# A change to a kernel

A Trainium2 kernel in raw Bass. Each change is traced through the code before it is run; then its result is given, and at the end why.

## The inputs

From the reference program:

~~~python
kernel_name = 'mk_conv_seq_d4_conv_nchw16_r4_045031'
~~~

The reference program's inputs, by name, type and shape:

~~~text
x: float32 [16, 16, 32, 32]
L0_conv_pn_g: float32 [1024]
L0_conv_pn_b: float32 [1024]
L0_conv_Wqk_p: float32 [1024, 2048]
L0_conv_Wv_p: float32 [1024, 1024]
L0_conv_conv_p_w: float32 [128, 1, 3, 3]
L0_conv_conv_p_b: float32 [128]
L0_conv_Wout_p: float32 [1024, 1024]
L0_conv_pln_g: float32 [1024]
L0_conv_pln_b: float32 [1024]
L0_conv_Wqk_w: float32 [1024, 2048]
L0_conv_wn_g: float32 [16384]
L0_conv_wn_b: float32 [16384]
L0_conv_Wv_w: float32 [16384, 1024]
L0_conv_conv_w_w: float32 [128, 1, 3, 3]
L0_conv_conv_w_b: float32 [128]
L0_conv_Wout_w: float32 [1024, 16384]
L1_conv_w1: float32 [16, 16, 3, 3]
L1_conv_b1: float32 [16]
L1_conv_w2: float32 [16, 16, 3, 3]
L1_conv_b2: float32 [16]
L2_conv_w1: float32 [16, 16, 3, 3]
L2_conv_b1: float32 [16]
L2_conv_w2: float32 [16, 16, 3, 3]
L2_conv_b2: float32 [16]
L3_conv_alpha_param: float32 []
L3_conv_beta_param: float32 []
~~~

## The kernel

This version passes the check below. Parts that the changes do not touch are left out, as marked.

~~~python
from contextlib import ExitStack
import concourse.bass as bass
from concourse import mybir
F32 = mybir.dt.float32
ALU = mybir.AluOpType
ACT = mybir.ActivationFunctionType
AX = mybir.AxisListType
P = 128
B, C, S = 16, 16, 32
HEADS = 8
PS = 8
PPW = S // PS
TOK = B * PPW * PPW
PD = PS * PS * C
WD = S * S * C
DH = PD // HEADS
KC = PD // P
TT = TOK // P
NBLK = TT * HEADS
BL = B // TT
G = 4
RG = S // G
WP = S + 2
ROWF = WP * B
ROW = S * B
NSLOT = 4
SLOTF = KC * 1024
HALFF = SLOTF // 2
QUARTERF = SLOTF // 4
PREFIX = ["q", "V0", "V1", "V2", "V3", "V4", "k", "V5", "V6", "V7", "v", "wq", "V8", "V9", "wk", "V10", "o",
          "V11", "V12", "V13", "V14", "V15"]
AFTER_Q = NSLOT + PREFIX.index("q")
NV = WD // P // KC
NO = WD // 1024
STEPS = 10
NCH = 4
CC = C // NCH
EARLY = 24
SLOTS = STEPS * NCH
LN_EPS, D_EPS, DT = 1e-5, 1e-6, 0.01
LN2 = 0.6931471805599453
NCONV = 4
WS = 2
EDGES = (0, 6, 12, 18, 24, 28, 32)
SLOTS_OF = tuple(e // WS for e in EDGES[1:])
WAVES = len(SLOTS_OF)
NPIECE = 4
QUAD = 32
def columns(w, layer):
    return (0 if w == 0 else EDGES[w] - 1 - layer), (S if w == WAVES - 1 else EDGES[w + 1] - 1 - layer)
CONV_INSIDE = {3: (0, 0), 4: (0, 1), 5: (0, 2), 6: (1, 0), 7: (1, 1), 8: (1, 2), 9: (2, 0), 10: (2, 1), 11: (2, 2),
               12: (3, 0), 13: (3, 2), 14: (4, 1), 15: (4, 3)}
CONV_AHEAD = {14: (4, 0)}
CONV_AFTER = {5: [(0, 3)], 8: [(1, 3)], 11: [(2, 3)], 12: [(3, 1)], 13: [(3, 3)], 14: [(4, 2)],
              15: [(5, layer) for layer in range(NCONV)]}
CONV_ORDER = [c for s_ in range(NO) for c in [d[s_] for d in (CONV_AHEAD, CONV_INSIDE) if s_ in d] + CONV_AFTER.get(s_, [])]
assert CONV_ORDER == [(w, layer) for w in range(WAVES) for layer in range(NCONV)]
def halo_rows(eng, copy, shifts, w, layer, source, waits, halo_sem):
    a_, b_ = columns(w, layer)
    src, halo = source
    at = slice(a_ * B, b_ * B)
    cols = lambda part, g0, g1, dw: src[part, g0:g1, a_ + dw:b_ + dw, :].rearrange("p g w b -> p g (w b)")
    for semaphore, count in waits:
        eng.wait_ge(semaphore, count)
    for dw in shifts:
        copy(halo[dw * QUAD:(dw + 1) * QUAD, 1:G, at], cols(slice(P - QUAD, P), 0, G - 1, dw)).then_inc(halo_sem, 1)
    for n, dw in enumerate(shifts):
        eng.wait_ge(halo_sem, (w * NCONV + layer) * 2 * len(shifts) + n + 1)
        copy(halo[dw * QUAD:dw * QUAD + C, 0:G - 1, at], cols(slice(0, C), 1, G, dw)).then_inc(halo_sem, 1)
def parts(x):
    return [(2, S)] if x < NCH - 1 else [(2, S // 2 + 1), (S // 2 + 1, S)]
def early_columns(half):
    return (EARLY, S) if half else (0, EARLY)
def conv_done(w, layer):
    return w * NCONV // 2 + layer // 2 + 1
PARAMS = [("pn_g", KC), ("pn_b", KC), ("pln_g", KC), ("pln_b", KC), ("wn_g", P), ("wn_b", P),
# ... lines 77 to 81 left out
    _at += _w
NPARAM = _at
UX = ((1, "SV"), (-1, "-SV"))
UY = ((0, "2DV"), (1, "DV"), (-1, "DV"))
UXY = ((2, "DS"), (1, "2DS"), (-1, "-2DS"), (-2, "-DS"))
UYY = ((0, "6DD"), (1, "4DD"), (-1, "4DD"), (2, "DD"), (-2, "DD"))
UXX = ((0, "-2SS"), (2, "SS"), (-2, "SS"))
MATS = ["SV", "-SV", "DV", "2DV", "SS", "-2SS", "DS", "2DS", "-2DS", "-DS", "DD", "4DD", "6DD"]
NF = (S - 2) * B
EDGE_BANK = (3, 4, 0, 1)
REST_BANK = (7, 7, 6, 5)
TURN0_BANK = {1: 0, 2: 2, 3: 4}
X3_AT = (2, 1, 3, 4)
MIXED, OUTER, STEP = 2, 3, 7
ONE, MINUS_TWO, ALPHA, BETA = range(2 * len(MATS), 2 * len(MATS) + 4)
NVM = (BETA + 1) * S
TURNS = NCH - 1
SEL = 2 * S - RG
class Slot:
    def __init__(self, k):
        self.k, self.q, self.live = k, k % 2, 1 <= k <= SLOTS
        self.i, self.c = (k - 1) // NCH, (k - 1) % NCH
        self.first = self.i == 0
def build(nc, x_patch, x_window, x_conv, params, wqk_p, wv_p, wout_p, wqk_w, wv_w, wout_w,
          conv_band, conv_halo, vmats, edge, select, image, out):
    with ExitStack() as ctx:
        def sb(name, cols):
            return ctx.enter_context(nc.sbuf_tensor(name, [P, cols], F32))
        def sem(name):
            return ctx.enter_context(nc.semaphore(name))
# ... lines 112 to 124 left out
        bank = ctx.enter_context(nc.psum_tensor("bank", [P, 8, 512], F32))
        def par(name):
            a, b = COL[name]
            return prm[:, a:b]
# ... lines 129 to 131 left out
        def quarter(k, n):
            return ring[:, (4 * (k % NSLOT) + n) * QUARTERF:(4 * (k % NSLOT) + n + 1) * QUARTERF].rearrange("p (k n) -> p k n", k=KC)
# ... lines 134 to 147 left out
        at = [0]
        def sm(cols):
            at[0] += cols
            return small[:, at[0] - cols:at[0]]
# ... lines 152 to 162 left out
        ld_patch, ld_prm, ld_win, ld_img = sem("ld_patch"), sem("ld_prm"), sem("ld_win"), sem("ld_img")
        ld_half = [sem(f"ld_half{r}") for r in range(2 * NSLOT)]
        ld_band, ld_vm, ld_edge, ld_sel = sem("ld_band"), sem("ld_vm"), sem("ld_edge"), sem("ld_sel")
        pe = {n: sem("pe_" + n) for n in (
            "slot_used", "patch_mean", "patch_var", "win_mean", "pool", "win_var", "pl_mean", "pl_var", "qkv",
            "scores", "vt", "pt", "attn", "out", "ds", "conv", "fld1", "fld2", "fldxy", "step", "hn", "edge", "chunk", "turn0")}
        ve = {n: sem("ve_" + n) for n in (
            "order", "consts", "patch_centred", "fl", "pool_sums", "win_sums", "win_centred", "win_sq_sums", "xw", "pl_sums",
            "pl_sq_sums", "pln", "negmax", "prob", "pf", "dsl", "stage", "conv", "bank_turn", "img",
            "clip1", "clipxy", "clip2", "slope", "outer", "khk", "khh", "u", "pad", "scales", "mats", "fin", "halo", "u_in", "band", "turn0")}
        ac = {n: sem("ac_" + n) for n in (
            "order", "patch_sq", "patch_std", "fl", "win_sq", "win_std", "pl_std", "qkv", "vt", "exp", "pt", "rows",
            "wwk", "wv", "conv", "p2", "sqr", "sqxy", "lnw", "psq", "w15", "ln", "invk", "invh", "low", "high", "x3",
            "halo", "u_in", "turn0")}
        po = {n: sem("po_" + n) for n in ("zero", "bandz", "padz", "cxy", "m", "num", "cross", "clip_k", "clip_h", "turnz")}
        st_image, ld_u = sem("st_image"), [sem(f"ld_u{c}") for c in range(NCH)]
        ld_turn = [[sem(f"ld_turn{t}_{c}") for c in range(NCH)] for t in range(1, NCH)]
        ld_last, st_out = [sem(f"ld_last{n}") for n in range(NPIECE)], sem("st_out")
        block = ctx.enter_context(nc.Block())
        CB = (RG + 2) * C
        bands = reg_c[:, 0:3 * NCONV * CB].rearrange("p (m n) -> p m n", n=CB)
        hmats = xw[:, 0:2 * NCONV * P].rearrange("p (m n) -> p m n", n=P)
        NB, NH = 3 * NCONV * 3 * C, NCONV * C
# ... lines 186 to 188 left out
        def halo_source(layer):
            return (xa4, halo_of[0]) if layer % 2 == 0 else (xb4, halo_of[1])
        def halo_waits(w, layer):
            if layer == 0:
                return [(ve["stage"], SLOTS_OF[w]), (po["zero"], 4)]
            before = ve if layer % 2 == 0 else ac
            return [(before["conv"], conv_done(w, layer - 1))]
        la = [0]
        def arena(cols):
            la[0] += cols
            return ring[:, la[0] - cols:la[0]]
        u = [reg_a[:, x * ROWF:(x + 1) * ROWF] for x in range(3)] + [reg_g[:, 0:ROWF]]
        u3 = lambda c: u[c].rearrange("p (w b) -> p w b", b=B)
        x3 = arena(NCH * ROW).rearrange("p (x n) -> p x n", x=NCH)
        edge_m = arena(P)
        dual = lambda cols: [arena(cols) for _ in range(2)]
        vm, sel = arena(NVM), arena(C * SEL)
        turned = arena(TURNS * NCH * ROWF).rearrange("p (t c n) -> p t c n", t=TURNS, c=NCH)
        u_in = lambda c: u[c][:, B:(S + 1) * B]
        u_half = lambda c, half: u[c][:, B + early_columns(half)[0] * B:B + early_columns(half)[1] * B]
        f01, f34, mix = dual(2 * NF), dual(2 * NF), dual(NF)
        p2, cxy, cross, mxy, sqm, num, slope, lnw = (dual(NF) for _ in range(8))
        ab, den, inv_h, kh = dual(2 * NF), dual(2 * NF), dual(NF), dual(2 * NF)
        clip_k, clip_h, low = dual(NF), dual(NF), dual(NF)
        assert la[0] <= NSLOT * SLOTF
        def bank_set(q):
            return 5 - 5 * q
        def rest_done(x):
            return {1: (ac["u_in"], 1), 3: (ac["u_in"], 2), 2: (ve["u_in"], 1), 0: (ve["u_in"], 2)}[x]
        def pair(q):
            return bank[:, bank_set(q):bank_set(q) + 2, 0:NF]
        def mat(n, quad):
            return vm[quad * QUAD:(quad + 1) * QUAD, n * S:(n + 1) * S]
        def half_ready(eng, k, h):
            eng.wait_ge(ld_half[2 * (k % NSLOT) + h], 16 * (k // NSLOT + 1 + (h == 1 and k % NSLOT == AFTER_Q % NSLOT and k >= AFTER_Q)))
        k1 = len(PREFIX)
        thin_kinds = [kind for kind in PREFIX if kind[0] in "Vw"]
        U_W = 2 * (max(thin_kinds.index("wq"), thin_kinds.index("wk")) + 1)
        U_V = 2 * len(thin_kinds)
        U_ALL = U_V + 2 * NO
        def released(k, h):
            kind = PREFIX[k] if k < k1 else None
            if kind in ("q", "k", "v"):
                return pe["qkv"], 4 * ("q", "k", "v").index(kind) + 2 * (h + 1)
            if kind == "o":
                return pe["out"], 2 * (h + 1)
            return pe["slot_used"], 2 * (thin_kinds.index(kind) if kind else len(thin_kinds) + k - k1) + h + 1
        @block.sync
        def _(sp):
# ... lines 238 to 272 left out
            sp.wait_ge(pe["slot_used"], U_ALL)
            sp.dma_start(vm[:, 0:ALPHA * S], vmats).then_inc(ld_vm, 16)
            sp.dma_start(sel, select).then_inc(ld_sel, 16)
            sp.dma_start(edge_m, edge).then_inc(ld_edge, 16)
            sp.wait_ge(po["padz"], 2)
            sp.wait_ge(ve["conv"], conv_done(WAVES - 2, NCONV - 1))
            to = image.rearrange("(c g r) n -> c g r n", c=C, g=G)
            for r in range(RG):
                sp.dma_start(to[:, :, r, :], xa4[r * C:(r + 1) * C, :, 1:1 + EARLY, :]).then_inc(st_image, 16)
            sp.wait_ge(st_image, 16 * RG)
            def early(x):
                sp.dma_start(u_half(x, 0), image[x * P:(x + 1) * P, :]).then_inc(ld_u[x], 16)
# ... lines 285 to 292 left out
            def turn(c):
                for t in range(1, NCH):
                    cut_ = QUAD * t
                    sp.dma_start(turned[cut_:P, t - 1, c, :], u[c][0:P - cut_, :]).then_inc(ld_turn[t - 1][c], 16)
                    sp.dma_start(turned[0:cut_, t - 1, c, :], u[c][P - cut_:P, :]).then_inc(ld_turn[t - 1][c], 16)
# ... lines 298 to 312 left out
        def _(te):
            def all_sum(dst, src, ready, value, signal):
                te.wait_ge(ready, value)
                te.matmul(dst, ones[:, :], src, start=True, stop=True).then_inc(pe[signal], 1)
# ... lines 317 to 347 left out
            def v_slot(s):
                k = PREFIX.index(f"V{s}")
                thin(k, lambda c: xw[:, (s * KC + c) * B:(s * KC + c) * B + 2 * B], 7, 0, s == 0, False)
            def keep_busy(times):
                for _ in range(times):
                    te.matmul(bank[:, 6, :], ones[:, :], prm[:, 0:512], start=True, stop=True)
# ... lines 354 to 369 left out
            def w_slot(kind):
                te.wait_ge(ve["pln"], 1)
                thin(PREFIX.index(kind), lambda c: pln[:, c * 2 * B:(c + 1) * 2 * B], 6, 256 * ("wq", "wk").index(kind), True, True)
# ... lines 373 to 441 left out
            te.matmul(bank[:, 3, 0:64], reg_b[:, 0:P], ident.rearrange("p (g b) -> p g b", g=G)[:, :, 0:B],
                      start=True, stop=True).then_inc(pe["ds"], 1)
            for n in range(11, NV):
                v_slot(n)
            def conv(w, layer):
# ... lines 447 to 460 left out
                for dw in range(3):
                    te.matmul(out_(0, G), bands[:, layer * 3 + dw, C:C + P], src[:, :, a_ + dw:b_ + dw, :],
                              start=(dw == 0), stop=False, skip_group_check=True)
                te.wait_ge(ac["halo"], 2 * (w * NCONV + layer + 1))
                te.wait_ge(ve["halo"], 4 * (w * NCONV + layer + 1))
                te.matmul(out_(0, G - 1), hmats[0:6 * C, layer, :], halo[0:6 * C, 0:G - 1, a_ * B:b_ * B],
                          start=False, stop=True, skip_group_check=True)
                te.matmul(out_(G - 1, G), hmats[0:6 * C, layer + NCONV, :], halo[0:6 * C, G - 1, a_ * B:b_ * B],
                          start=False, stop=True, skip_group_check=True).then_inc(pe["conv"], 1)
            for s_ in range(NO):
                i, m = s_ // NSLOT, s_ % NSLOT
                te.wait_ge(ve["bank_turn"], s_ + 1)
                if s_ == SLOTS_OF[0]:
                    te.wait_ge(ve["band"], 2 * G + 3)
                if s_ in CONV_AHEAD:
                    conv(*CONV_AHEAD[s_])
# ... lines 477 to 481 left out
            te.wait_ge(ve["conv"], conv_done(WAVES - 1, NCONV - 1))
            def chunk_rest(x, to, t):
                for g in range(G):
                    for j in range(CC):
                        from_ = (x * CC + j) * SEL + (G - 1 - g) * RG
                        at_ = slice(QUAD * ((j + t) % NCH), QUAD * ((j + t) % NCH + 1))
                        ins = te.matmul(bank[at_, to, 0:(S - EARLY) * B], sel[:, from_:from_ + S],
                                        xa4[:, g, 1 + EARLY:1 + S, :], start=(g == 0), stop=(g == G - 1), skip_group_check=True)
                return ins
            chunk_rest(1, REST_BANK[1], 0).then_inc(pe["chunk"], 1)
            for t in (2, 1, 3):
                chunk_rest(0, TURN0_BANK[t], t).then_inc(pe["turn0"], 1)
            def stencil(field, a, t, terms, n):
                off, m = terms[n]
                m = MATS.index(m) + (0 if a.first else len(MATS))
                whole = (u[a.c] if t == 0 else turned[:, t - 1, a.c, :]).rearrange("p (w b) -> p w b", b=B)
                for j in range(NCH):
                    at_ = slice(QUAD * ((j + t) % NCH), QUAD * ((j + t) % NCH + 1))
                    last = te.matmul(bank[QUAD * j:QUAD * (j + 1), field, 0:NF], mat(m, (j + t) % NCH), whole[at_, 2 + off:S + off, :],
                                     start=(n == 0), stop=(n == len(terms) - 1), skip_group_check=True)
                return last
            def add(to, m, from_, start, stop):
                for j in range(NCH):
                    at_ = slice(QUAD * j, QUAD * (j + 1))
                    last = te.matmul(bank[at_, to, 0:NF], mat(m, j), from_[at_, :], start=start, stop=stop, skip_group_check=True)
                return last
            def slot_step(k):
                now, old, older = Slot(k), Slot(k - 1), Slot(k - 2)
                if old.live:
                    te.wait_ge(ld_turn[2][old.c], 32 * (old.i + 1))
                    if old.k == 1:
                        te.wait_ge(ve["turn0"], 2)
                    if old.k > 1:
                        te.wait_ge(ve["clip2"], old.k - 1)
                    stencil(OUTER + 1, old, 3, UYY, 0)
                    stencil(MIXED, old, 2, UXY, 2)
                    if old.k > 1:
                        te.wait_ge(ve["clip2"], old.k - 1)
                    stencil(OUTER, old, 1, UXX, 0)
                    stencil(MIXED, old, 2, UXY, 3).then_inc(pe["fldxy"], 1)
                if older.live:
                    te.wait_ge(ve["outer"], older.k)
                    add(bank_set(older.q) + 1, ONE, ab[older.q][:, 0:NF], True, False)
                if old.live:
# ... lines 526 to 531 left out
                if older.live:
                    te.wait_ge(po["cross"], older.k)
                    add(bank_set(older.q) + 1, MINUS_TWO, cross[older.q], False, True).then_inc(pe["hn"], 1)
                if old.live:
                    stencil(OUTER + 1, old, 3, UYY, 3)
                if now.live:
                    te.wait_ge(ld_turn[1][now.c], 32 * (now.i + 1))
                    if now.k == 1:
                        te.wait_ge(ve["turn0"], 1)
                    if now.k > 1:
                        te.wait_ge(ve["clipxy"], now.k - 1)
                    stencil(MIXED, now, 2, UXY, 0)
                if old.live:
# ... lines 545 to 551 left out
                if now.live:
                    stencil(MIXED, now, 2, UXY, 1)
                    te.wait_ge(ld_turn[0][now.c], 32 * (now.i + 1))
                    if now.k == 1:
                        te.wait_ge(ac["turn0"], 1)
                    if now.k > 2:
                        te.wait_ge(ve["khk"], now.k - 2)
                    if now.k == 2:
                        te.wait_ge(*rest_done(3))
                    stencil(bank_set(now.q), now, 1, UY, 0)
                if older.live:
                    te.wait_ge(po["clip_k"], older.k)
                    if older.k > 1:
                        te.wait_ge(ve["u"], older.k - 1)
                    add(STEP, ALPHA, clip_k[older.q], True, False)
                if now.live:
                    if now.k > 2:
                        te.wait_ge(ve["khh"], now.k - 2)
                    elif now.k == 2:
                        te.wait_ge(*rest_done(2))
                    stencil(bank_set(now.q) + 1, now, 2, UX, 0)
                    stencil(bank_set(now.q), now, 1, UY, 1)
                if older.live:
                    te.wait_ge(po["clip_h"], older.k)
                    add(STEP, BETA, clip_h[older.q], False, True).then_inc(pe["step"], 1)
                if now.live:
                    stencil(bank_set(now.q) + 1, now, 2, UX, 1)
                    stencil(bank_set(now.q), now, 1, UY, 2).then_inc(pe["fld1"], 1)
            te.wait_ge(ld_vm, 16)
            te.wait_ge(ve["mats"], 2)
            for k in range(1, SLOTS + 2):
                slot_step(k)
            te.wait_ge(ld_edge, 16)
            for x in range(NCH):
                if x == NCH - 1:
                    slot_step(SLOTS + 2)
                if x < 2:
                    te.wait_ge(ve["clip2"], SLOTS)
                else:
                    te.wait_ge(ve["khk"], SLOTS - 1)
                    te.wait_ge(ve["khh"], SLOTS - 1)
                te.wait_ge(ve["u"], SLOTS - NCH + x + 1)
                for n, (a_, b_) in enumerate(parts(x)):
                    te.matmul(bank[:, EDGE_BANK[x] + n, 0:(b_ - a_) * B], edge_m, u[x][:, a_ * B:b_ * B],
                              start=True, stop=True).then_inc(pe["edge"], 1)
        @block.vector
        def _(v):
            n_order = [0]
            def then(ins):
                n_order[0] += 1
                ins.then_inc(ve["order"], 1)
                v.wait_ge(ve["order"], n_order[0])
            def kb(row, k):
                return row.unsqueeze(1).to_broadcast([P, k, row.shape[1]])
# ... lines 606 to 660 left out
            for n in range(4):
# ... lines 662 to 664 left out
                then(v.scalar_tensor_tensor(prob[:, 4 * n:4 * n + 4, :],
                                            bank[:, n, :].rearrange("p (i k) -> p i k", k=P), DH ** -0.5,
                                            kb(par("mask"), 4), ALU.mult, ALU.add))
            v.tensor_reduce(negmax, prob, AX.X, ALU.max, negate=True).then_inc(ve["negmax"], 1)
            v.wait_ge(ac["vt"], 4)
            then(v.tensor_scalar(reg_g[:, :], reg_f[:, :], par("cp_w")[:, 4:5], par("cp_b"), ALU.mult, ALU.add))
# ... lines 671 to 725 left out
            then(v.tensor_scalar(reg_b[:, 0:64], ones[:, 0:64], ds[:, 0:1], None, ALU.mult))
            v.tensor_scalar(reg_b[:, 64:128], ones[:, 0:64], ds[:, 1:2], None, ALU.mult).then_inc(ve["dsl"], 1)
            v.wait_ge(pe["ds"], 1)
            for t in range(TT):
# ... lines 730 to 744 left out
            for n in range(2):
                taps = band_of[n].rearrange("p (m n) -> p m n", n=3 * C)
                for j in range(G):
                    q0, r = j * QUAD, 2 * j + n
                    o = bands[q0:q0 + QUAD, :, r * C:(r + 3) * C]
                    if n:
                        v.wait_ge(ve["band"], j + 1)
                        v.tensor_tensor(o, o, taps[q0:q0 + QUAD], ALU.add).then_inc(ve["band"], 1)
                    else:
                        v.tensor_copy(o, taps[q0:q0 + QUAD]).then_inc(ve["band"], 1)
            v.wait_ge(ac["wv"], 1)
            wv_s, w0, t1, t2 = (reg_b[:, 256 * n:256 * n + 256] for n in range(4))
# ... lines 757 to 767 left out
            for o, which in ((hmats[0:6 * C, 0:NCONV, P - C:P], "even"), (hmats[0:6 * C, 0:NCONV, 0:C], "odd"),
                             (hmats[0:6 * C, NCONV:, 0:C], "odd")):
                v.tensor_scalar(o, halo_in, par(which)[0:6 * C], None, ALU.mult).then_inc(ve["band"], 1)
            def conv(w, layer):
                a_, b_ = columns(w, layer)
                v.wait_ge(pe["conv"], w * NCONV + layer + 1)
                xv = xa4[:, :, 1 + a_:1 + b_, :]
                v.scalar_tensor_tensor(
                    xv, bank[:, layer % 2, 0:G * (b_ - a_) * B].rearrange("p (g w b) -> p g w b", g=G, b=B),
                    par("conv_b")[:, layer:layer + 1], xv, ALU.add, ALU.add).then_inc(ve["conv"], 1)
            for n in ("alpha", "beta"):
                then(v.scalar_tensor_tensor(par(n), par(n), -1.0, par(n), ALU.mult, ALU.max))
            v.tensor_scalar(dt_ab, prm[:, COL["alpha"][0]:COL["beta"][1]], DT, None, ALU.mult).then_inc(ve["scales"], 1)
            def halo_and_conv(w, layer):
                halo_rows(v, v.tensor_copy, (1, 2), w, layer, halo_source(layer), halo_waits(w, layer), ve["halo"])
                if layer % 2:
                    conv(w, layer)
            for s_ in range(NO):
# ... lines 786 to 792 left out
                v.wait_ge(ve["bank_turn"], s_ + NSLOT + 1)
                xv = xa4[:, :, 1 + WS * s_:1 + WS * (s_ + 1), :]
                got = tr.rearrange("p (g w b) -> p g w b", g=G, b=2 * B)[:, :, :, 0:B]
                v.tensor_tensor(xv, xv, got, ALU.add).then_inc(ve["stage"], 1)
                for w, layer in CONV_AFTER.get(s_, ()):
                    halo_and_conv(w, layer)
            def rest_in(x):
                v.wait_ge(pe["chunk"], {2: 2, 0: 4}[x])
                v.tensor_copy(u_half(x, 1), bank[:, REST_BANK[x], 0:(S - EARLY) * B]).then_inc(ve["u_in"], 1)
            def slot_step(k):
                now, old, older = Slot(k), Slot(k - 1), Slot(k - 2)
                two = lambda a_: a_.rearrange("p (x n) -> p x n", x=2)
                if old.live:
                    v.wait_ge(ac["p2"], old.k)
                    v.wait_ge(ac["sqr"], old.k)
                    v.scalar_tensor_tensor(slope[old.q], pair(old.q)[:, 1, :], 1.0, p2[old.q], ALU.add, ALU.add).then_inc(ve["slope"], 1)
                    v.wait_ge(pe["fld2"], old.k)
                    v.tensor_scalar(two(f34[old.q]), bank[:, OUTER:OUTER + 2, 0:NF], 10.0, -10.0, ALU.min, ALU.max).then_inc(ve["clip2"], 1)
                    v.wait_ge(ve["clip2"], old.k)
                    v.scalar_tensor_tensor(two(ab[old.q]), pair(old.q), 1.0, two(f34[old.q]), ALU.add, ALU.mult).then_inc(ve["outer"], 1)
                    if old.k == 1:
                        rest_in(0)
                if now.live:
                    v.wait_ge(pe["fld1"], now.k)
                    v.tensor_scalar(two(f01[now.q]), pair(now.q), 10.0, -10.0, ALU.min, ALU.max).then_inc(ve["clip1"], 1)
                    v.wait_ge(pe["fldxy"], now.k)
                    v.tensor_scalar(mix[now.q], bank[:, MIXED, 0:NF], 10.0, -10.0, ALU.min, ALU.max).then_inc(ve["clipxy"], 1)
                    if now.k == 1:
                        rest_in(2)
                if older.live:
                    v.wait_ge(ac["high"], older.k)
                    if older.first:
                        v.wait_ge(ac["x3"], X3_AT[older.c])
                    inner = u[older.c][:, 2 * B:S * B]
                    v.scalar_tensor_tensor(inner, bank[:, STEP, 0:NF], DT, inner, ALU.subtract, ALU.add).then_inc(ve["u"], 1)
                if old.live:
                    v.wait_ge(po["num"], old.k)
                    v.wait_ge(ac["invk"], old.k)
                    v.tensor_tensor(kh[old.q][:, 0:NF], num[old.q], pair(old.q)[:, 0, :], ALU.mult).then_inc(ve["khk"], 1)
                if older.live:
                    if older.k <= SLOTS - NCH:
                        v.wait_ge(ve["u"], older.k)
                        image_ = u3(older.c)
                        v.tensor_copy(image_[:, 1:S + 1:S - 1, :], image_[:, 2:S:S - 3, :]).then_inc(ve["pad"], 1)
                if old.live:
                    v.wait_ge(pe["hn"], old.k)
                    v.wait_ge(ac["invh"], old.k)
                    v.tensor_tensor(kh[old.q][:, NF:2 * NF], pair(old.q)[:, 1, :], inv_h[old.q], ALU.mult).then_inc(ve["khh"], 1)
            v.wait_ge(ld_vm, 16)
            for n, m in enumerate((ALPHA, BETA)):
                v.tensor_scalar(vm[:, m * S:(m + 1) * S], vm[:, ONE * S:(ONE + 1) * S], dt_ab[:, n:n + 1], None, ALU.mult).then_inc(ve["mats"], 1)
            for n, t in enumerate((2, 3)):
                v.wait_ge(pe["turn0"], 2 * n + 1)
                v.tensor_copy(turned[:, t - 1, 0, B + EARLY * B:B + S * B], bank[:, TURN0_BANK[t], 0:(S - EARLY) * B]).then_inc(ve["turn0"], 1)
            v.wait_ge(po["padz"], 2)
            v.wait_ge(ve["scales"], 1)
            def finish(x):
                v.wait_ge(ac["x3"], NCH)
                x3c = x3[:, x, :].rearrange("p (w b) -> p w b", b=B)
                for n, (a_, b_) in enumerate(parts(x)):
                    v.wait_ge(pe["edge"], x + n + 1)
                    got = bank[:, EDGE_BANK[x] + n, 0:(b_ - a_) * B].rearrange("p (w b) -> p w b", b=B)
                    inner = x3c[:, a_ - 1:b_ - 1, :]
                    v.scalar_tensor_tensor(inner, got, 0.7, inner, ALU.mult, ALU.add).then_inc(ve["fin"], 1)
                    w0, w1 = (0 if a_ == 2 else S - 1), (S if b_ == S else 1)
                    step, from_ = max(w1 - w0 - 1, 1), (b_ - a_ - 1 if a_ > 2 else 0)
                    rim = x3c[:, w0:w1:step, :]
                    v.scalar_tensor_tensor(rim, got[:, from_::max(b_ - a_ - 1, 1), :] if w1 - w0 > 1 else got[:, from_:from_ + 1, :], 0.7,
                                           rim, ALU.mult, ALU.add).then_inc(ve["fin"], 1)
            for k in range(1, SLOTS + 2):
                slot_step(k)
            for x in range(NCH - 1):
                finish(x)
            slot_step(SLOTS + 2)
            finish(NCH - 1)
        @block.scalar
        def _(a):
            a.dma_start(prm[:, :], params).then_inc(ld_prm, 16)
            nc.scalar.preload_act_table_set("sqrt_and_others")
            a.wait_ge(ve["consts"], 1)
            for h in range(2):
                at_h = slice(h * KC * TOK // 2, (h + 1) * KC * TOK // 2)
                a.wait_ge(ve["patch_centred"], h + 1)
                a.activation(reg_b[:, at_h], reg_a[:, at_h], ACT.Square).then_inc(ac["patch_sq"], 1)
            a.wait_ge(pe["patch_var"], 1)
            a.activation(rstd_p, bank[:, 1, 0:TOK], ACT.Sqrt, bias=eps_ln, scale=1.0 / PD).then_inc(ac["patch_std"], 1)
            a.wait_ge(ld_prm, 16)
            for c in range(KC):
                a.wait_ge(ve["fl"], c + 1)
                a.activation(fl[:, c, :], fl[:, c, :], ACT.Identity, bias=par("pn_b")[:, c:c + 1]).then_inc(ac["fl"], 1)
            a.wait_ge(ve["win_centred"], 1)
            a.activation(reg_g[:, :], xw[:, 0:P * B], ACT.Square).then_inc(ac["win_sq"], 1)
            for n in range(4):
                if n == 1:
                    a.wait_ge(pe["pl_var"], 1)
                    a.activation(pl_rstd, bank[:, 1, 0:B], ACT.Sqrt, bias=eps_ln, scale=1.0 / PD).then_inc(ac["pl_std"], 1)
                if n == 2:
                    a.wait_ge(pe["win_var"], 1)
                    a.activation(wrstd, bank[:, 2, 0:B], ACT.Sqrt, bias=eps_ln, scale=1.0 / WD).then_inc(ac["win_std"], 1)
                a.wait_ge(pe["qkv"], n + 1)
                a.activation(reg_c[:, n * 512:(n + 1) * 512], bank[:, 4 + n % 2, :], ACT.Copy).then_inc(ac["qkv"], 1)
# ... lines 894 to 925 left out
            for w, layer in CONV_ORDER:
                a_, b_ = columns(w, layer)
                halo_rows(a, lambda o, i: a.activation(o, i, ACT.Copy), (0,), w, layer, halo_source(layer),
                          halo_waits(w, layer), ac["halo"])
                if layer % 2:
                    continue
                a.wait_ge(pe["conv"], w * NCONV + layer + 1)
                a.activation(xb4[:, :, 1 + a_:1 + b_, :],
                             bank[:, layer % 2, 0:G * (b_ - a_) * B].rearrange("p (g w b) -> p g w b", g=G, b=B),
                             ACT.Relu, bias=par("conv_b")[:, layer:layer + 1]).then_inc(ac["conv"], 1)
            def rest_in(x):
                a.wait_ge(pe["chunk"], {1: 1, 3: 3}[x])
                a.activation(u_half(x, 1), bank[:, REST_BANK[x], 0:(S - EARLY) * B], ACT.Copy).then_inc(ac["u_in"], 1)
            def share(x):
                a.wait_ge(ld_u[x], 16)
                a.wait_ge(*rest_done(x))
                a.activation(x3[:, x, :], u_in(x), ACT.Copy, scale=0.3).then_inc(ac["x3"], 1)
            def slot_step(k):
                now, old, older = Slot(k), Slot(k - 1), Slot(k - 2)
                if old.live:
                    a.wait_ge(ve["clip1"], old.k)
                    a.activation(pair(old.q), f01[old.q].rearrange("p (x n) -> p x n", x=2), ACT.Square).then_inc(ac["sqr"], 1)
                    if old.k == 1:
                        rest_in(3)
                    a.wait_ge(ve["clipxy"], old.k)
                    a.activation(sqm[old.q], mix[old.q], ACT.Square).then_inc(ac["sqxy"], 1)
                    a.wait_ge(ve["slope"], old.k)
                    a.activation(lnw[old.q], slope[old.q], ACT.Ln, bias=D_EPS).then_inc(ac["lnw"], 1)
                    a.wait_ge(ve["slope"], old.k)
                    a.activation(den[old.q][:, 0:NF], slope[old.q], ACT.Square).then_inc(ac["psq"], 1)
                    a.wait_ge(ac["lnw"], old.k)
                    a.activation(den[old.q][:, NF:2 * NF], lnw[old.q], ACT.Exp, bias=LN2, scale=1.5).then_inc(ac["w15"], 1)
                if older.live:
                    a.wait_ge(pe["step"], older.k)
                    a.activation(low[older.q], bank[:, STEP, 0:NF], ACT.Relu, bias=DT, scale=-1.0).then_inc(ac["low"], 1)
                if old.live:
                    a.wait_ge(ac["psq"], old.k)
                    a.wait_ge(ac["w15"], old.k)
                    a.activation(den[old.q], den[old.q], ACT.Ln, bias=D_EPS).then_inc(ac["ln"], 1)
                if older.live:
                    a.wait_ge(ac["low"], older.k)
                    a.activation(bank[:, STEP, 0:NF], low[older.q], ACT.Relu, bias=2 * DT, scale=-1.0).then_inc(ac["high"], 1)
                if now.live:
                    a.wait_ge(ve["clip1"], now.k)
                    a.activation(p2[now.q], f01[now.q][:, 0:NF], ACT.Square).then_inc(ac["p2"], 1)
                if old.live:
                    a.wait_ge(ve["outer"], old.k)
                    a.wait_ge(ac["ln"], old.k)
                    a.activation(pair(old.q)[:, 0, :], den[old.q][:, 0:NF], ACT.Exp, scale=-1.0).then_inc(ac["invk"], 1)
                    if old.k == 1:
                        for x in (0, 2, 3):
                            share(x)
                    a.wait_ge(ac["ln"], old.k)
                    a.activation(inv_h[old.q], den[old.q][:, NF:2 * NF], ACT.Exp, scale=-1.0).then_inc(ac["invh"], 1)
            a.wait_ge(po["padz"], 2)
            rest_in(1)
            a.wait_ge(pe["turn0"], 2)
            a.activation(turned[:, 0, 0, B + EARLY * B:B + S * B], bank[:, TURN0_BANK[1], 0:(S - EARLY) * B], ACT.Copy).then_inc(ac["turn0"], 1)
            share(1)
            for k in range(1, SLOTS + 3):
                slot_step(k)
        @block.gpsimd
        def _(p):
            p.memset(xa[:, :], 0.0).then_inc(po["zero"], 1)
            p.wait_ge(pe["scores"], 4)
            p.memset(reg_d[:, :], 0.0).then_inc(po["zero"], 1)
            p.wait_ge(ve["img"], TT)
            p.memset(bands, 0.0).then_inc(po["bandz"], 1)
            p.wait_ge(po["bandz"], 1)
            p.dma_start(band_in, conv_band).then_inc(ld_band, 16)
            p.dma_start(reg_g[0:6 * C, NB:NB + NH], conv_halo).then_inc(ld_band, 16)
            p.wait_ge(pe["slot_used"], U_V)
            p.memset(hmats, 0.0).then_inc(po["bandz"], 1)
            p.memset(reg_e[:, :], 0.0).then_inc(po["zero"], 1)
            p.wait_ge(ve["pf"], 4)
            p.memset(reg_f[:, :], 0.0).then_inc(po["zero"], 1)
            p.memset(reg_a[:, :], 0.0).then_inc(po["padz"], 1)
            p.wait_ge(ve["band"], 2 * G + 3)
            p.memset(reg_g[:, :], 0.0).then_inc(po["padz"], 1)
            p.wait_ge(pe["slot_used"], U_ALL)
            p.memset(turned[:, :, 0, :].rearrange("p t (w b) -> p t w b", b=B)[:, :, 0:S + 2:S + 1, :], 0.0).then_inc(po["turnz"], 1)
            def slot_step(k):
                now, old = Slot(k), Slot(k - 1)
                if old.live:
                    p.wait_ge(ve["clipxy"], old.k)
                    p.wait_ge(po["cxy"], old.k)
                    p.tensor_tensor(cross[old.q], cxy[old.q], mix[old.q], ALU.mult).then_inc(po["cross"], 1)
                    p.wait_ge(ve["clip2"], old.k)
                    p.tensor_tensor(mxy[old.q], f34[old.q][:, 0:NF], f34[old.q][:, NF:2 * NF], ALU.mult).then_inc(po["m"], 1)
                    p.wait_ge(ac["sqxy"], old.k)
                    p.wait_ge(po["m"], old.k)
                    p.tensor_tensor(num[old.q], mxy[old.q], sqm[old.q], ALU.subtract).then_inc(po["num"], 1)
                if now.live:
                    p.wait_ge(ve["clip1"], now.k)
                    p.tensor_tensor(cxy[now.q], f01[now.q][:, 0:NF], f01[now.q][:, NF:2 * NF], ALU.mult).then_inc(po["cxy"], 1)
                if old.live:
                    p.wait_ge(ve["khk"], old.k)
                    p.tensor_scalar(clip_k[old.q], kh[old.q][:, 0:NF], 5.0, -5.0, ALU.min, ALU.max).then_inc(po["clip_k"], 1)
                    p.wait_ge(ve["khh"], old.k)
                    p.tensor_scalar(clip_h[old.q], kh[old.q][:, NF:2 * NF], 5.0, -5.0, ALU.min, ALU.max).then_inc(po["clip_h"], 1)
            for k in range(1, SLOTS + 2):
                slot_step(k)
    return nc
def vertical_operators(np):
    sv = np.eye(S) * 2 + np.eye(S, k=1) + np.eye(S, k=-1)
    dv = np.eye(S, k=1) - np.eye(S, k=-1)
    edge = np.eye(S)
    edge[0], edge[S - 1] = edge[1], edge[S - 2]
    ops = {"SV": sv / 8, "DV": dv / 8, "SS": sv @ sv / 64, "DS": dv @ sv / 64, "DD": dv @ dv / 64}
    def op(name):
        factor = name[:-2]
        return {"": 1, "-": -1}.get(factor) or int(factor), ops[name[-2:]]
    mats = [(op(n)[0] * op(n)[1]).T for n in MATS] + [(op(n)[0] * op(n)[1] @ edge).T for n in MATS] + [np.eye(S), -2 * np.eye(S)]
    return (np.tile(np.concatenate(mats, 1), (NCH, 1)).astype(np.float32), np.kron(np.eye(CC), edge.T).astype(np.float32))
def kernel(**inputs):
# ... lines 1041 to 1061 left out
    d["conv_band"] = np.tile(conv_w[:, :, :, ::-1, :].transpose(2, 0, 4, 3, 1).reshape(C, 3 * NCONV * 3 * C), (RG, 1))
# ... lines 1063 to 1066 left out
    cols = {
# ... lines 1068 to 1073 left out
        "conv_b": np.tile(conv_b.T, (RG, 1)),
# ... lines 1075 to 1087 left out
    for n in ("x_patch", "x_window", "x_conv", "params", "wqk_p", "wv_p", "wout_p", "wqk_w", "wv_w", "wout_w",
# ... lines 1089 to 1091 left out
        args.append(nc.dram_tensor(n, arrays[n].shape, F32, kind="ExternalInput").ap())
    args.append(nc.dram_tensor("image", (C * S, EARLY * B), F32).ap())
    args.append(nc.dram_tensor("out", (NCH * P, ROW), F32, kind="ExternalOutput").ap())
# ... lines 1095 to 1099 left out
~~~

## The check

Each version is built for the chip and then run in the instruction-level simulator with its race detector on. The run must end, and the outputs must be finite and agree with the reference within bounds. A version can fail by a data race, a semaphore race, a deadlock, NaN or inf, wrong values, a read of memory that it has not written, or a refusal by the build. The simulator fills memory that was never written with NaN and refuses most reads of bytes that still belong to an earlier tile.

## Change 1, to the kernel above

~~~diff
--- before.py
+++ after.py
@@ -88,7 +88,7 @@
 UXX = ((0, "-2SS"), (2, "SS"), (-2, "SS"))
 MATS = ["SV", "-SV", "DV", "2DV", "SS", "-2SS", "DS", "2DS", "-2DS", "-DS", "DD", "4DD", "6DD"]
 NF = (S - 2) * B
-EDGE_BANK = (3, 4, 0, 1)
+EDGE_BANK = (2, 0, 1, 3)
 REST_BANK = (7, 7, 6, 5)
 TURN0_BANK = {1: 0, 2: 2, 3: 4}
 X3_AT = (2, 1, 3, 4)
@@ -169,7 +169,7 @@
         ve = {n: sem("ve_" + n) for n in (
             "order", "consts", "patch_centred", "fl", "pool_sums", "win_sums", "win_centred", "win_sq_sums", "xw", "pl_sums",
             "pl_sq_sums", "pln", "negmax", "prob", "pf", "dsl", "stage", "conv", "bank_turn", "img",
-            "clip1", "clipxy", "clip2", "slope", "outer", "khk", "khh", "u", "pad", "scales", "mats", "fin", "halo", "u_in", "band", "turn0")}
+            "clip1", "clipxy", "clip2", "slope", "outer", "khk", "khh", "u", "pad", "scales", "mats", "fin", "shift", "halo", "u_in", "band", "turn0")}
         ac = {n: sem("ac_" + n) for n in (
             "order", "patch_sq", "patch_std", "fl", "win_sq", "win_std", "pl_std", "qkv", "vt", "exp", "pt", "rows",
             "wwk", "wv", "conv", "p2", "sqr", "sqxy", "lnw", "psq", "w15", "ln", "invk", "invh", "low", "high", "x3",
@@ -211,6 +211,7 @@
         ab, den, inv_h, kh = dual(2 * NF), dual(2 * NF), dual(NF), dual(2 * NF)
         clip_k, clip_h, low = dual(NF), dual(NF), dual(NF)
         assert la[0] <= NSLOT * SLOTF
+        halves = (slice(0, NF // 2), slice(NF // 2, NF))
         def bank_set(q):
             return 5 - 5 * q
         def rest_done(x):
@@ -500,11 +501,14 @@
                     last = te.matmul(bank[QUAD * j:QUAD * (j + 1), field, 0:NF], mat(m, (j + t) % NCH), whole[at_, 2 + off:S + off, :],
                                      start=(n == 0), stop=(n == len(terms) - 1), skip_group_check=True)
                 return last
-            def add(to, m, from_, start, stop):
+            def add(to, m, from_, start, stop, cols=slice(0, NF)):
                 for j in range(NCH):
                     at_ = slice(QUAD * j, QUAD * (j + 1))
-                    last = te.matmul(bank[at_, to, 0:NF], mat(m, j), from_[at_, :], start=start, stop=stop, skip_group_check=True)
+                    last = te.matmul(bank[at_, to, cols], mat(m, j), from_[at_, cols], start=start, stop=stop, skip_group_check=True)
                 return last
+            def edge_of(x):
+                te.wait_ge(ve["u"], SLOTS - NCH + x + 1)
+                te.matmul(bank[:, EDGE_BANK[x], 0:NF], edge_m, u[x][:, 2 * B:S * B], start=True, stop=True).then_inc(pe["edge"], 1)
             def slot_step(k):
                 now, old, older = Slot(k), Slot(k - 1), Slot(k - 2)
                 if old.live:
@@ -559,6 +563,10 @@
                     if now.k == 2:
                         te.wait_ge(*rest_done(3))
                     stencil(bank_set(now.q), now, 1, UY, 0)
+                if old.k == SLOTS:
+                    te.wait_ge(ld_edge, 16)
+                    te.wait_ge(ve["clipxy"], SLOTS)
+                    edge_of(0)
                 if older.live:
                     te.wait_ge(po["clip_k"], older.k)
                     if older.k > 1:
@@ -581,19 +589,32 @@
             te.wait_ge(ve["mats"], 2)
             for k in range(1, SLOTS + 2):
                 slot_step(k)
-            te.wait_ge(ld_edge, 16)
-            for x in range(NCH):
-                if x == NCH - 1:
-                    slot_step(SLOTS + 2)
-                if x < 2:
-                    te.wait_ge(ve["clip2"], SLOTS)
-                else:
-                    te.wait_ge(ve["khk"], SLOTS - 1)
-                    te.wait_ge(ve["khh"], SLOTS - 1)
-                te.wait_ge(ve["u"], SLOTS - NCH + x + 1)
-                for n, (a_, b_) in enumerate(parts(x)):
-                    te.matmul(bank[:, EDGE_BANK[x] + n, 0:(b_ - a_) * B], edge_m, u[x][:, a_ * B:b_ * B],
-                              start=True, stop=True).then_inc(pe["edge"], 1)
+            last = Slot(SLOTS)
+            te.wait_ge(ve["khk"], SLOTS - 1)
+            edge_of(1)
+            te.wait_ge(ve["clip2"], SLOTS)
+            for n, cols in enumerate(halves):
+                te.matmul(bank[:, EDGE_BANK[last.c] + n, 0:NF // 2], edge_m, u[last.c][:, 2 * B:S * B][:, cols],
+                          start=True, stop=False, skip_group_check=True)
+            te.wait_ge(ve["outer"], SLOTS)
+            for n, cols in enumerate(halves):
+                add(bank_set(last.q) + 1, ONE, ab[last.q][:, 0:NF], True, False, cols)
+                add(bank_set(last.q) + 1, ONE, ab[last.q][:, NF:2 * NF], False, False, cols)
+                if n == 0:
+                    te.wait_ge(po["cross"], SLOTS)
+                add(bank_set(last.q) + 1, MINUS_TWO, cross[last.q], False, True, cols).then_inc(pe["hn"], 1)
+            te.wait_ge(po["clip_k"], SLOTS)
+            te.wait_ge(ve["u"], SLOTS - 1)
+            for n, cols in enumerate(halves):
+                add(STEP, ALPHA, clip_k[last.q], True, False, cols)
+                te.wait_ge(po["clip_h"], SLOTS + n)
+                add(STEP, BETA, clip_h[last.q], False, True, cols).then_inc(pe["step"], 1)
+            te.wait_ge(ve["khh"], SLOTS - 1)
+            edge_of(2)
+            for n, cols in enumerate(halves):
+                te.wait_ge(ac["high"], SLOTS + n)
+                te.matmul(bank[:, EDGE_BANK[last.c] + n, 0:NF // 2], edge_m, slope[last.q][:, cols],
+                          start=False, stop=True, skip_group_check=True).then_inc(pe["edge"], 1)
         @block.vector
         def _(v):
             n_order = [0]
@@ -799,6 +820,19 @@
             def rest_in(x):
                 v.wait_ge(pe["chunk"], {2: 2, 0: 4}[x])
                 v.tensor_copy(u_half(x, 1), bank[:, REST_BANK[x], 0:(S - EARLY) * B]).then_inc(ve["u_in"], 1)
+            def finish(x):
+                v.wait_ge(ac["x3"], NCH)
+                x3c = x3[:, x, :].rearrange("p (w b) -> p w b", b=B)
+                for n, (a_, b_) in enumerate(parts(x)):
+                    v.wait_ge(pe["edge"], x + n + 1)
+                    got = bank[:, EDGE_BANK[x] + n, 0:(b_ - a_) * B].rearrange("p (w b) -> p w b", b=B)
+                    inner = x3c[:, a_ - 1:b_ - 1, :]
+                    v.scalar_tensor_tensor(inner, got, 0.7, inner, ALU.mult, ALU.add).then_inc(ve["fin"], 1)
+                    w0, w1 = (0 if a_ == 2 else S - 1), (S if b_ == S else 1)
+                    step, from_ = max(w1 - w0 - 1, 1), (b_ - a_ - 1 if a_ > 2 else 0)
+                    rim = x3c[:, w0:w1:step, :]
+                    v.scalar_tensor_tensor(rim, got[:, from_::max(b_ - a_ - 1, 1), :] if w1 - w0 > 1 else got[:, from_:from_ + 1, :], 0.7,
+                                           rim, ALU.mult, ALU.add).then_inc(ve["fin"], 1)
             def slot_step(k):
                 now, old, older = Slot(k), Slot(k - 1), Slot(k - 2)
                 two = lambda a_: a_.rearrange("p (x n) -> p x n", x=2)
@@ -810,6 +844,8 @@
                     v.tensor_scalar(two(f34[old.q]), bank[:, OUTER:OUTER + 2, 0:NF], 10.0, -10.0, ALU.min, ALU.max).then_inc(ve["clip2"], 1)
                     v.wait_ge(ve["clip2"], old.k)
                     v.scalar_tensor_tensor(two(ab[old.q]), pair(old.q), 1.0, two(f34[old.q]), ALU.add, ALU.mult).then_inc(ve["outer"], 1)
+                    if old.k == SLOTS:
+                        finish(0)
                     if old.k == 1:
                         rest_in(0)
                 if now.live:
@@ -834,10 +870,17 @@
                         v.wait_ge(ve["u"], older.k)
                         image_ = u3(older.c)
                         v.tensor_copy(image_[:, 1:S + 1:S - 1, :], image_[:, 2:S:S - 3, :]).then_inc(ve["pad"], 1)
-                if old.live:
+                if old.live and old.k < SLOTS:
                     v.wait_ge(pe["hn"], old.k)
                     v.wait_ge(ac["invh"], old.k)
                     v.tensor_tensor(kh[old.q][:, NF:2 * NF], pair(old.q)[:, 1, :], inv_h[old.q], ALU.mult).then_inc(ve["khh"], 1)
+                elif old.live:
+                    v.wait_ge(ac["invh"], SLOTS)
+                    for n, cols in enumerate(halves):
+                        v.wait_ge(pe["hn"], SLOTS + n)
+                        v.tensor_tensor(kh[old.q][:, NF:2 * NF][:, cols], pair(old.q)[:, 1, cols], inv_h[old.q][:, cols], ALU.mult).then_inc(ve["khh"], 1)
+                        if n == 0:
+                            finish(1)
             v.wait_ge(ld_vm, 16)
             for n, m in enumerate((ALPHA, BETA)):
                 v.tensor_scalar(vm[:, m * S:(m + 1) * S], vm[:, ONE * S:(ONE + 1) * S], dt_ab[:, n:n + 1], None, ALU.mult).then_inc(ve["mats"], 1)
@@ -846,24 +889,11 @@
                 v.tensor_copy(turned[:, t - 1, 0, B + EARLY * B:B + S * B], bank[:, TURN0_BANK[t], 0:(S - EARLY) * B]).then_inc(ve["turn0"], 1)
             v.wait_ge(po["padz"], 2)
             v.wait_ge(ve["scales"], 1)
-            def finish(x):
-                v.wait_ge(ac["x3"], NCH)
-                x3c = x3[:, x, :].rearrange("p (w b) -> p w b", b=B)
-                for n, (a_, b_) in enumerate(parts(x)):
-                    v.wait_ge(pe["edge"], x + n + 1)
-                    got = bank[:, EDGE_BANK[x] + n, 0:(b_ - a_) * B].rearrange("p (w b) -> p w b", b=B)
-                    inner = x3c[:, a_ - 1:b_ - 1, :]
-                    v.scalar_tensor_tensor(inner, got, 0.7, inner, ALU.mult, ALU.add).then_inc(ve["fin"], 1)
-                    w0, w1 = (0 if a_ == 2 else S - 1), (S if b_ == S else 1)
-                    step, from_ = max(w1 - w0 - 1, 1), (b_ - a_ - 1 if a_ > 2 else 0)
-                    rim = x3c[:, w0:w1:step, :]
-                    v.scalar_tensor_tensor(rim, got[:, from_::max(b_ - a_ - 1, 1), :] if w1 - w0 > 1 else got[:, from_:from_ + 1, :], 0.7,
-                                           rim, ALU.mult, ALU.add).then_inc(ve["fin"], 1)
             for k in range(1, SLOTS + 2):
                 slot_step(k)
-            for x in range(NCH - 1):
-                finish(x)
-            slot_step(SLOTS + 2)
+            v.tensor_scalar(x3[:, NCH - 1, :], x3[:, NCH - 1, :], -0.7 * DT, None, ALU.add).then_inc(ve["shift"], 1)
+            finish(2)
+            v.wait_ge(ve["shift"], 1)
             finish(NCH - 1)
         @block.scalar
         def _(a):
@@ -982,8 +1012,14 @@
             a.wait_ge(pe["turn0"], 2)
             a.activation(turned[:, 0, 0, B + EARLY * B:B + S * B], bank[:, TURN0_BANK[1], 0:(S - EARLY) * B], ACT.Copy).then_inc(ac["turn0"], 1)
             share(1)
-            for k in range(1, SLOTS + 3):
+            for k in range(1, SLOTS + 2):
                 slot_step(k)
+            last = Slot(SLOTS)
+            for n, cols in enumerate(halves):
+                a.wait_ge(pe["step"], SLOTS + n)
+                a.activation(low[last.q][:, cols], bank[:, STEP, cols], ACT.Relu, bias=DT, scale=-1.0).then_inc(ac["low"], 1)
+                a.wait_ge(ac["low"], SLOTS + n)
+                a.activation(slope[last.q][:, cols], low[last.q][:, cols], ACT.Relu, bias=2 * DT, scale=-1.0).then_inc(ac["high"], 1)
         @block.gpsimd
         def _(p):
             p.memset(xa[:, :], 0.0).then_inc(po["zero"], 1)
@@ -1021,8 +1057,13 @@
                 if old.live:
                     p.wait_ge(ve["khk"], old.k)
                     p.tensor_scalar(clip_k[old.q], kh[old.q][:, 0:NF], 5.0, -5.0, ALU.min, ALU.max).then_inc(po["clip_k"], 1)
-                    p.wait_ge(ve["khh"], old.k)
-                    p.tensor_scalar(clip_h[old.q], kh[old.q][:, NF:2 * NF], 5.0, -5.0, ALU.min, ALU.max).then_inc(po["clip_h"], 1)
+                    if old.k < SLOTS:
+                        p.wait_ge(ve["khh"], old.k)
+                        p.tensor_scalar(clip_h[old.q], kh[old.q][:, NF:2 * NF], 5.0, -5.0, ALU.min, ALU.max).then_inc(po["clip_h"], 1)
+                    else:
+                        for n, cols in enumerate(halves):
+                            p.wait_ge(ve["khh"], SLOTS + n)
+                            p.tensor_scalar(clip_h[old.q][:, cols], kh[old.q][:, NF:2 * NF][:, cols], 5.0, -5.0, ALU.min, ALU.max).then_inc(po["clip_h"], 1)
             for k in range(1, SLOTS + 2):
                 slot_step(k)
     return nc
~~~

### Trace

1. The diff in order.
 - `EDGE_BANK` becomes (2, 0, 1, 3).
 - A semaphore `ve["shift"]` is added.
 - `halves` is (0:240, 240:480), since NF = 480.
 - TensorE: `add` takes `cols`. `edge_of` is new, and `edge_of(0)` moves into step 41. The tail replaces `slot_step(42)` and the edge loop, splitting bank 6 (`hn`), bank 7 (`step`) and banks 3 and 4 (edge 3) into halves.
 - VectorE: `finish` moves up. `finish(0)` and `finish(1)` run inside step 41, the last `khh` is halved, the `x3[3]` shift is added and `slot_step(42)` goes.
 - ScalarE: step 42 is replaced by two halves that write `slope` instead of bank 7.
 - GpSimd: the last `clip_h` is halved.

2. Constants. SLOTS = 40. Slot 40 has q = 0, c = 3 and uses banks 5 and 6. Slot 39 has q = 1 and uses banks 0 and 1. MIXED is bank 2, OUTER is banks 3 and 4, STEP is bank 7. `parts(3)` gives columns 2..17 and 17..32, each 15*16 = 240 wide, so the halves agree with it. `parts(0..2)` give 480, equal to `edge_of`'s `0:NF`.

3. `edge_of(0)`, bank 2, in TensorE step 41. Could it overwrite MIXED before it is read? `te.wait_ge(ve["clipxy"], SLOTS)` covers the read for slot 40, whose producer `fldxy` = 40 stands earlier in the same step. The input needs `u` >= 37, which is `u[0]` after slot 37, issued in VectorE step 39. VectorE reaches clipxy 40 in step 40 without anything later from TensorE. `finish(0)` follows outer 40 and waits for edge 1. TensorE's edge 0 waits only on clipxy 40, u 37 and `ld_edge`, so no cycle appears. Lines 545 to 551 are left out, but they precede this point.

4. `edge_of(1)`, bank 0, waits khk 39 and u 38. The removed loop waited khh 39 too for this bank, so does something still read it? khh 39 reads `pair(1)[:, 1, :]`, which is bank 1. The last bank 0 reader of slot 39 is khk 39; its ScalarE writer is ordered ahead by `ac["invk"]`, and VectorE is strict FIFO. `edge_of(2)`, bank 1, follows `te.wait_ge(ve["khh"], SLOTS - 1)` and u 39. Both banks are free.

5. Edge 3, banks 3 and 4. `te.wait_ge(ve["clip2"], SLOTS)` frees them. The first matmul reads `u[3]` as slot 36 left it; u >= 38 has been waited for, and the pad columns 1 and 32 are outside 2..31. The group stays open while TensorE writes banks 6, 7 and 1. By the Trainium skill a `first_mm` clears bits only in its own bank and quadrants, so the later `start=False` matmul of `slope` still adds. That closes the accumulation.

6. Arithmetic. The old update was u + high - DT. The new one is edge*u + edge*high, with -0.7*DT put into `x3[3]`. Every row of `edge` is one-hot, so its sum is 1 and the shift is exact up to rounding. It covers all ROW columns, the rim included. VectorE passed `ac["x3"]` >= 4 in `finish(0)` before it, and waits `shift` 1 before `finish(3)`. No wrong value follows.

7. Counts. Edge: 1, 2, 3, then 4 and 5; `finish(3)` waits 4 and 5. `fin` keeps its order and totals 2, 4, 6, 10. `hn` 40 and 41 match `SLOTS + n`, as do `khh`, `clip_h`, `step`, `low` and `high`. `ve["u"]` now ends at 39; the printed waits ask at most 39. The store lines of the sync queue are left out, but `fin` is unchanged.

8. Deadlock in the tail. hn 40 and 41 need outer 40 and cross 40. khh 40 needs hn 40 and invh 40; `finish(1)` between the halves needs edge 2, issued before hn. clip_h 40 needs khh 40, clip_h 41 needs khh 41. TensorE's step halves wait for those in turn, plus u 39, which needs step 39 from TensorE's step 41. The chain is acyclic.

9. `slope[0]` reuse. ScalarE writes it after lnw 40 and psq 40 read it on the same engine, both of which were waited for before `ln`. TensorE reads each half after high 40 and 41. No hazard appears there.

10. Bank 6 halves. Half 0 ends with `add(bank_set(last.q) + 1, MINUS_TWO, cross[last.q], False, True, cols).then_inc(pe["hn"], 1)`. The n = 1 trip then issues `add(..., ONE, ab..., True, False, cols)` into columns 240:480 of the same bank 6, with no wait: the only wait inside is under `if n == 0`. Meanwhile hn 40 releases VectorE's `v.tensor_tensor(..., pair(old.q)[:, 1, cols], ...)`, which reads columns 0:240 of bank 6. Does anything order these two? TensorE next waits `po["clip_k"]`, which comes after half 1 is issued. VectorE waits invh 40, from ScalarE, which says nothing about half 1. So twelve TensorE writes into bank 6 are unordered with a VectorE read of the same bank in all four quadrants. The bytes are disjoint, but the Trainium skill's PSUM page says that two engines on one bank and quadrant collide even at disjoint columns, and that the hardware does not arbitrate.

11. Could timing hide it? invh 40 comes two activations after outer 40, and TensorE starts half 0 at about the same outer 40. The split exists so that half 1 runs under the read of half 0, and no semaphore excludes the overlap.

12. Bank 7 repeats it. After the first `.then_inc(pe["step"], 1)` the next trip issues `add(STEP, ALPHA, ..., True, False, cols)` into columns 240:480 at once, while ScalarE's `a.activation(low[last.q][:, cols], bank[:, STEP, cols], ...)` reads columns 0:240. `po["clip_h"]` 41 stands after that ALPHA write and does not depend on ScalarE. In the old code each `step` group was complete before ScalarE read the bank, and the next group waited for `ve["u"]`. The old final edge used separate banks for its halves, as edge 3 still does; `hn` and `step` do not.

13. Weighing. Values, counts, waits and operands close. What remains is bank 6 first, then bank 7: a TensorE write and another engine's access to one bank with no ordering, present on every schedule as a missing order. The doubt is whether the race detector judges by bank or by byte; by byte the halves are disjoint and the version would pass. The forecast is a race reported as a PSUM bank conflict, first at bank 6.

Verdict before the run: it fails with a data race (chance of passing: 40 in 100).

### Result

The version failed with a data race.

~~~text
PsumBankConflict: PSUM bank conflict (core 0): DVE READ(bank) and the earlier PE WRITE(bank) both use PSUM bank 6, partitions 0-31, and nothing orders them: the earlier instruction is PE instruction #5128 and engine DVE is only synchronized with PE instructions through #5119.
Prior Instruction I-6191 :  PE Matmult out=[dt.float32@bank_set+3312:[[4096, 32], [1, 240]]] in=[dt.float32@ring_set+17520:[[32768, 32], [1, 240]], dt.float32@ring_set+3040:[[32768, 32], [1, 32]]] start_tensor_calc=False stop_tensor_calc=True tile_size=(32, 32) tile_position=(0, 0) 
Current Instruction I-7561 : DVE TensorTensor wait:S[pe_hn]>=40 out=[dt.float32@ring_set+28320:[[32768, 128], [1, 240]]] in=[dt.float32@bank_set+3072:[[4096, 128], [1, 240]], dt.float32@ring_set+26880:[[32768, 128], [1, 240]]] op=AluOpType.mult  update:S[ve_khh]++1
~~~

## Trying a fix

Step 10 found it: 3312 = 6*512 + 240 is half 1 of `hn`, and PE #5128 is its first `MINUS_TWO` write, while `pe_hn` 40 covers only #5119. Half 1 needs its own bank: bank 1 for `hn` and, against step 12's twin, bank 5 for `step`.

~~~diff
--- before.py
+++ after.py
@@ -90,4 +90,6 @@
 NF = (S - 2) * B
 EDGE_BANK = (2, 0, 1, 3)
+HN_BANK = (6, 1)
+STEP_BANK = (7, 5)
 REST_BANK = (7, 7, 6, 5)
 TURN0_BANK = {1: 0, 2: 2, 3: 4}
@@ -598,17 +600,17 @@
                           start=True, stop=False, skip_group_check=True)
             te.wait_ge(ve["outer"], SLOTS)
+            te.wait_ge(ve["khh"], SLOTS - 1)
             for n, cols in enumerate(halves):
-                add(bank_set(last.q) + 1, ONE, ab[last.q][:, 0:NF], True, False, cols)
-                add(bank_set(last.q) + 1, ONE, ab[last.q][:, NF:2 * NF], False, False, cols)
+                add(HN_BANK[n], ONE, ab[last.q][:, 0:NF], True, False, cols)
+                add(HN_BANK[n], ONE, ab[last.q][:, NF:2 * NF], False, False, cols)
                 if n == 0:
                     te.wait_ge(po["cross"], SLOTS)
-                add(bank_set(last.q) + 1, MINUS_TWO, cross[last.q], False, True, cols).then_inc(pe["hn"], 1)
+                add(HN_BANK[n], MINUS_TWO, cross[last.q], False, True, cols).then_inc(pe["hn"], 1)
             te.wait_ge(po["clip_k"], SLOTS)
             te.wait_ge(ve["u"], SLOTS - 1)
             for n, cols in enumerate(halves):
-                add(STEP, ALPHA, clip_k[last.q], True, False, cols)
+                add(STEP_BANK[n], ALPHA, clip_k[last.q], True, False, cols)
                 te.wait_ge(po["clip_h"], SLOTS + n)
-                add(STEP, BETA, clip_h[last.q], False, True, cols).then_inc(pe["step"], 1)
-            te.wait_ge(ve["khh"], SLOTS - 1)
+                add(STEP_BANK[n], BETA, clip_h[last.q], False, True, cols).then_inc(pe["step"], 1)
             edge_of(2)
             for n, cols in enumerate(halves):
@@ -879,5 +881,5 @@
                     for n, cols in enumerate(halves):
                         v.wait_ge(pe["hn"], SLOTS + n)
-                        v.tensor_tensor(kh[old.q][:, NF:2 * NF][:, cols], pair(old.q)[:, 1, cols], inv_h[old.q][:, cols], ALU.mult).then_inc(ve["khh"], 1)
+                        v.tensor_tensor(kh[old.q][:, NF:2 * NF][:, cols], bank[:, HN_BANK[n], cols], inv_h[old.q][:, cols], ALU.mult).then_inc(ve["khh"], 1)
                         if n == 0:
                             finish(1)
@@ -1018,5 +1020,5 @@
             for n, cols in enumerate(halves):
                 a.wait_ge(pe["step"], SLOTS + n)
-                a.activation(low[last.q][:, cols], bank[:, STEP, cols], ACT.Relu, bias=DT, scale=-1.0).then_inc(ac["low"], 1)
+                a.activation(low[last.q][:, cols], bank[:, STEP_BANK[n], cols], ACT.Relu, bias=DT, scale=-1.0).then_inc(ac["low"], 1)
                 a.wait_ge(ac["low"], SLOTS + n)
                 a.activation(slope[last.q][:, cols], low[last.q][:, cols], ACT.Relu, bias=2 * DT, scale=-1.0).then_inc(ac["high"], 1)
~~~

Each half now has its own bank. Bank 1 is free once `khh` 39 has been waited for, and `edge_of(2)` reuses it only after `clip_h` 41, which follows the read by `khh` 41. Bank 5 is free because `clip_k` 40 follows `khk` 40. No count changes and the moved wait is satisfied before `outer` 40. The risk left is a second fault that the conflict hid, likely in the output stores, whose lines are left out. Chance of passing: 86 in 100.

The patched version passed the check.

The pass confirms that separate banks remove the reported conflict; the patched version was not run on a chip. The patch cures the fault and keeps the split and its overlap. The moved `khh` 39 wait adds no real order, since VectorE issues `outer` 40 later. The bank 7 hunk was not tested alone. The forecast's likely fault in the output stores was a guess at left-out lines, and none showed.

## Why change 1 failed

The deciding rule is on the Trainium skill's PSUM page: a bank and quadrant is the unit, even at disjoint columns.

Before the change one `hn` covered the whole bank, and its reuse waited on `ve["khh"]`.

On a chip. A chip would be harmed too where the accesses overlap: the page gives `PSUM_COLLISION`, status 1004 and wrong data for colliding reads. Not run there.

The trace in hindsight. The forecast was right. Step 10 decided it and holds.

The result settles step 13's doubt, "whether the race detector judges by bank or by byte": the message is a `PsumBankConflict` and says that both "use PSUM bank 6, partitions 0-31", and the byte ranges are disjoint. Step 11's timing stays untested.

Step 12's second fault, bank 7, follows from the printed lines by the same rule, though the message does not name it. One clause of step 12 is too wide: `po["clip_h"]` 41 does depend on ScalarE, since VectorE waits for `ac["invh"]` 40 before both halves of `khh`. It does not depend on ScalarE's read of bank 7, so the finding stands. The patched version does not have it: `STEP_BANK = (7, 5)` moves half 1 to bank 5, behind the wait for `clip_k` 40, which follows `khk` 40, and ScalarE reads `STEP_BANK[n]`.

Step 3 noted lines 545 to 551 as left out; nothing in the finding needs them.

To carry over. When a PSUM result is split by columns so that TensorE fills one half while another engine reads the other, check that the halves lie in different banks, or that a wait separates the second write from the first read.
